# A change to a kernel

A Trainium2 kernel in raw Bass. Each change is traced through the code before it is run; then its result is given, and at the end why.

## The inputs

The reference program's inputs, by name, type and shape:

~~~text
x: float32 [1250, 512]
src: int32 [40000]
dst: int32 [40000]
edge_attr_128: float32 [40000, 128]
edge_weight: float32 [40000]
L0_gnn_wc: float32 [512, 512]
L0_gnn_wn: float32 [512, 512]
L0_gnn_bias: float32 [512]
L1_gnn_Wq: float32 [2, 512, 512]
L1_gnn_bq: float32 [2, 512]
L1_gnn_Wk: float32 [2, 512, 512]
L1_gnn_Wv: float32 [2, 512, 512]
L1_gnn_Wo: float32 [2, 512, 512]
L1_gnn_bo: float32 [2, 512]
L1_gnn_W1: float32 [2, 256, 512]
L1_gnn_b1: float32 [2, 256]
L1_gnn_W2: float32 [2, 512, 256]
L1_gnn_b2: float32 [2, 512]
L1_gnn_g1: float32 [2, 512]
L1_gnn_beta1: float32 [2, 512]
L1_gnn_g2: float32 [2, 512]
L1_gnn_beta2: float32 [2, 512]
L1_gnn_ln_g: float32 [512]
L1_gnn_ln_b: float32 [512]
L2_gnn_W: float32 [512, 512]
L2_gnn_b: float32 [512]
L3_gnn_W_edge: float32 [128, 512]
L3_gnn_b_edge: float32 [512]
L3_gnn_eps: float32 []
L3_gnn_W1: float32 [512, 1024]
L3_gnn_b1: float32 [1024]
L3_gnn_g1: float32 [1024]
L3_gnn_be1: float32 [1024]
L3_gnn_W2: float32 [1024, 512]
L3_gnn_b2: float32 [512]
L3_gnn_g2: float32 [512]
L3_gnn_be2: float32 [512]
L3_gnn_gA: float32 [512]
L3_gnn_bA: float32 [512]
L3_gnn_M1: float32 [512, 1024]
L3_gnn_M2: float32 [1024, 512]
L3_gnn_gB: float32 [512]
L3_gnn_bB: float32 [512]
~~~

## The kernel

This version passes the check below. Parts that the changes do not touch are left out, as marked.

~~~python
import collections
import concourse.bass as bass
from concourse import mybir
F32 = mybir.dt.float32
F32R = mybir.dt.float32r
F16 = mybir.dt.float16
BF16 = mybir.dt.bfloat16
I32 = mybir.dt.int32
U32 = mybir.dt.uint32
U16 = mybir.dt.uint16
ALU = mybir.AluOpType
ACT = mybir.ActivationFunctionType
AX = mybir.AxisListType.X
P = 128
N = 1250
D = 512
E = 40000
NB = -(-N // P)
NP = NB * P
KC = D // P
EC = 320
EP = E // EC
assert EP * EC == E and EP <= P
GT = 4
GE = GT * P
# ... lines 26 to 30 left out
NG = (E + NB * (GE - 1)) // GE
NT = NG * GT
NPAIR = NG + 2 * NB
NTX = NT + GT
assert NT <= 512 and NG % 4 == 0
H = 8
DH = D // H
HP = H // 2
FF = 256
LAYERS = 2
ED = 128
# ... lines 42 to 47 left out
class Steps:
    def __init__(self, nc, eng, sem):
        self.sem, self.eng, self.n = nc.alloc_semaphore(sem) if isinstance(sem, str) else sem, eng, 0
# ... lines 51 to 56 left out
class Region:
    times = collections.Counter()
    def __init__(self, nc, start, end):
        self.nc, self.at, self.end = nc, start, end
    def take(self, name, shape, dt):
        size = {F32: 4, F32R: 4, I32: 4, U32: 4, F16: 2, BF16: 2, U16: 2}[dt]
        for n in shape[1:]:
            size *= n
        Region.times[name] += 1
        again = f"_{Region.times[name]}" if Region.times[name] > 1 else ""
        t = self.nc.alloc_sbuf_tensor_at(name + again, shape, dt, offset=self.at)
        self.at += -(-size // 32) * 32
        assert self.at <= self.end, (name, self.at, self.end)
        return t
class Norm:
# ... lines 72 to 76 left out
    def stats(self, dve, me, b, *rows):
        for j, piece in enumerate(rows):
            me.mark(dve.bn_stats(self.pieces[:, b, j, :], piece))
        dve.wait_ge(me.sem, me.n)
        me.mark(dve.bn_aggr(self.mean_var[:, b, :], self.pieces[:, b, 0:len(rows), :]))
    def variance(self, dve, me, ready, first=0, end=None):
        dve.wait_ge(me.sem, me.n)
        dve.tensor_scalar(self.var[:, first:end], self.mean_var[:, first:end, 1], EPS, None, ALU.add).then_inc(ready, 1)
    def invert(self, dve, me, first=0, end=None):
        me.then(dve.reciprocal(self.dev[:, first:end], self.dev[:, first:end]))
    def affine(self, dve, me, b, rows, gain, shift):
        me.then(dve.scalar_tensor_tensor(rows, rows, self.mean_var[:, b, 0:1], gain, ALU.subtract, ALU.mult))
        return dve.scalar_tensor_tensor(rows, rows, self.dev[:, b:b + 1], shift, ALU.mult, ALU.add)
    def apply(self, dve, b, rows):
        return dve.tensor_scalar(rows, rows, self.mean_var[:, b, 0:1], self.dev[:, b:b + 1], ALU.subtract, ALU.mult)
def gate(eng, sem, value, passed):
    eng.wait_ge(sem, value)
    eng.sem_inc(passed, 1)
# ... lines 95 to 130 left out
PE_COLS = 168
PARTS = 5
SHOTS, UPDATE = 9, 4
def updates_to(column):
# ... lines 135 to 144 stand in the diff
        if n % 8 == 0 and i:
            pool.wait_ge(scattered[u], 128 * i)
        pool.indirect_dma_start(
            out=slots_dram, out_offset=bass.IndirectOffsetOnAxis(ap=edge_pos[:, c:c + 1], axis=0),
            in_=rec[:, c, :], in_offset=None, bounds_check=slots - 1, oob_is_err=False).then_inc(scattered[u], 16)
def sort_edges(nc, k, a):
    S = nc.alloc_semaphore
# ... lines 152 to 162 left out
    r = Region(nc, k.beta_end, k.acc_end)
# ... lines 164 to 175 left out
    slot_row, slot_tile, pos3 = r.take("slot_row", [P, EC], F32), r.take("slot_tile", [P, EC], F32), r.take("pos3", [P, EC], U32)
    ew_high, ew_low = r.take("ew_high", [P, EC], F32R), r.take("ew_low", [P, EC], F32R)
    rings = Region(nc, k.beta_end, k.beta_end + 4 * 512 * CLEARED)
    row_hot = rings.take("row_hot", [P, SHOTS, NT], F32R)
    col_hot = rings.take("col_hot", [P, SHOTS, P], BF16)
    col_part = rings.take("col_part", [P, SHOTS, PARTS, P], F32R)
# ... lines 182 to 204 left out
    with nc.Block() as block:
        T, THROUGH, AHEAD, M, PAIRS, FROM = range(6)
# ... lines 207 to 232 left out
        def _(pool):
            constants(pool, k, made)
            pool.iota(k.rec[:, :, 3], pattern=[[1, EC]], base=0, channel_multiplier=0,
                      allow_small_or_imprecise_dtypes=True).then_inc(id_made, 1)
            pool.wait_ge(id_made, 1)
            pool.wait_ge(columns_made, 1)
            pool.tensor_scalar(k.rec[:, :, 3], k.rec[:, :, 3], id_col[:, 1:2], None, ALU.add).then_inc(id_made, 1)
            pool.wait_ge(w_high_made, 1)
            pool.tensor_tensor(ew_low[:], ew_s[:], ew_high[:].bitcast(F32), ALU.subtract).then_inc(w_low_made, 1)
            pool.wait_ge(id_made, 2)
            pool.wait_ge(rec_copied, 2)
            pool.wait_ge(pos_ready, 1)
            pool.wait_ge(prefilled, 16)
            scatter_edges(pool, PE_COLS, pos3, k.rec, k.slots3_dram, P * NT, scattered)
            for u in range(2):
                pool.wait_ge(scattered[u], 16 * len([n for n in range(EC - PE_COLS) if n // 8 % 2 == u]))
            pool.wait_ge(placed, 1)
            pool.memset(acc_c[:, CLEARED - BY_DVE_LAST - BY_POOL:CLEARED - BY_DVE_LAST, :], 0.0)
        @block.vector
        def _(dve):
# ... lines 253 to 315 left out
            assert terms == NK3
# ... lines 317 to 324 left out
            def column(c):
                u = c % SHOTS
                if c >= SHOTS:
                    dve.wait_ge(cols_weighted, c - SHOTS + 1)
                dve.tensor_scalar(col_hot[0:EP, u, :], k.row128[0:EP, :], slot_row[0:EP, c:c + 1], None, ALU.is_equal).then_inc(cols_hot, 1)
                if c >= SHOTS:
                    dve.wait_ge(tile_placed, updates_to(c - SHOTS))
# ... lines 332 to 338 left out
            for c in range(SHOTS):
                column(c)
# ... lines 341 to 356 left out
            me.then(dve.tensor_reduce(group, reached[:], axis=AX, op=ALU.add))
            me.then(dve.tensor_tensor(group, group, k.part_of[:, 0:1], ALU.add))
            me.then(dve.tensor_scalar(of_pair[:, 0:1], group, float(NG), float(GT), ALU.min, ALU.mult))
            me.then(dve.tensor_scalar(group, group, float(NG), None, ALU.min))
# ... lines 361 to 386 left out
            me.then(dve.tensor_scalar(k.blk_f[:], k.groups_row[0:1, 0:NG], first_group[0:1, 1:2], None, ALU.is_ge))
            for b in range(2, NB):
                me.then(dve.scalar_tensor_tensor(k.blk_f[:], k.groups_row[0:1, 0:NG], first_group[0:1, b:b + 1], k.blk_f[:], ALU.is_ge, ALU.add))
# ... lines 390 to 393 left out
            for c in range(SHOTS, PE_COLS):
                column(c)
                n = dense_behind(c - DVE_BEHIND)
                if n is not None and NB <= n < 2 * NB:
# ... lines 398 to 421 left out
        def _(pe):
# ... lines 423 to 452 left out
            for n in range(FIRST_DENSE - 1):
                dense(n)
            sum_terms(0, 8)
            dense(FIRST_DENSE - 1)
            sum_terms(8, NK3).then_inc(pos_summed, 1)
            pe.wait_ge(pos_ready, 1)
            for c in range(PE_COLS):
                u = c % SHOTS
# ... lines 461 to 467 left out
                if n is not None and n < 2 * NB:
# ... lines 469 to 479 left out
        def _(act):
# ... lines 481 to 490 left out
            for n in range(FIRST_DENSE):
# ... lines 492 to 495 left out
            for c in range(PE_COLS):
                u = c % SHOTS
                act.wait_ge(cols_hot, c + 1)
                if c >= SHOTS:
                    act.wait_ge(tile_placed, updates_to(c - SHOTS))
# ... lines 501 to 503 left out
                if c >= ACT_BEHIND:
                    n = dense_behind(c - ACT_BEHIND)
                    if n is not None and n < NB:
# ... lines 507 to 511 left out
            for q, (part, to) in enumerate(zip(MOVED, (k.src_idx, k.slot_dst, k.id_idx))):
                act.wait_ge(merged, q + 1)
                act.copy(to[:], slots[:, :, part])
def edge_matrices(nc, k):
    S = nc.alloc_semaphore
# ... lines 517 to 524 left out
    with nc.Block() as block:
        @block.vector
        def _(dve):
            held = dve.alloc_register("pair_word")
            def load(turn):
                dve.reg_load(held, words[0:1, bass.ds(turn, 1)])
            def word_held():
                return dve.snap(held, min_val=0, max_val=2 ** 31 - 1)
            def group_at(word, shift):
                return ((word >> shift) & 127).with_bounds(min_val=0, max_val=NG), ((word >> shift + 7) & 3).with_bounds(min_val=0, max_val=2)
            def build(g, u, group, third):
                tile0, col = dve.snap(group * GT), dve.snap(third * C3)
                def of_tiles(values):
                    return values[:, bass.ds(tile0, GT)].unsqueeze(1).to_broadcast([P, P, GT])
                dve.tensor_tensor(hot_dst[:, u], k.row_of_each[:], of_tiles(k.slot3_dst), ALU.is_equal).then_inc(hots_built, 1)
                for j in range(GT):
# ... lines 541 to 543 left out
                    last = dve.tensor_scalar(hot_src[:, u, j, 0:C3], k.node_row[:, bass.ds(col, C3)], k.slot3_src[:, bass.ds(tile0 + j, 1)], None, ALU.is_equal)
                last.then_inc(hots_built, 1)
            def add(g, u, block_of, third, following=None):
                to = dve.snap(block_of * NP + third * C3)
                dve.wait_ge(added, g * 2 + 4)
                for c, acc in enumerate((acc_c, acc_a)):
                    dve.wait_ge(chunk_done, g * 2 + c + 5)
                    rows = acc[:, bass.ds(to, C3)]
                    dve.tensor_tensor(rows, k.bank[:, 2 * u + c, 0:C3], rows, ALU.add).then_inc(added, 1)
                    if c == 0 and following is not None:
                        load(following)
            def add_first(g, word):
                add(g, 0, (word >> 27).with_bounds(min_val=0, max_val=NB - 1), ((word >> 25) & 3).with_bounds(min_val=0, max_val=2))
            def add_second(g, word, following=None):
                add(g, 1, ((word >> 9) & 15).with_bounds(min_val=0, max_val=NB - 1), ((word >> 7) & 3).with_bounds(min_val=0, max_val=2), following)
            dve.sem_inc(added, 4)
            load(NPAIR // 2)
            build(0, 0, *group_at(word_held(), 0))
            load(0)
# ... lines 563 to 573 left out
        def _(act):
            with act.Fori(0, NPAIR // 2) as i:
                for u in range(2):
                    g = i * 2 + u
                    act.wait_ge(chunk_done, g * 2 + 2)
                    tile0 = act.value_load(k.tile0[0:1, bass.ds(g, 1)], min_val=0, max_val=NT)
                    act.wait_ge(hots_built, g * 2 + 1)
                    for j in range(GT):
                        for q in range(2):
                            last = act.activation(hot_rest[:, u, j, q, :], hot_dst[:, u, :, j], ACT.Copy, scale=k.slot_w[:, 1 + q, bass.ds(tile0 + j, 1)])
                    last.then_inc(weighted, 1)
        @block.tensor
        def _(pe):
            pe.sem_inc(chunk_done, 4)
            with pe.Fori(0, NPAIR // 2) as i:
                for u in range(2):
                    g = i * 2 + u
                    pe.wait_ge(hots_built, g * 2 + 2)
                    for c in range(2):
                        pe.wait_ge(added, g * 2 + c + 1)
                        for j in range(GT):
                            m = pe.matmul(k.bank[:, 2 * u + c, 0:C3], (hot_dst, hot_first)[c][:, u, :, j], hot_src[:, u, j, 0:C3],
                                          start=(j == 0), stop=(c == 0 and j == GT - 1))
                        if c:
                            pe.wait_ge(weighted, g + 1)
                            for j in range(GT):
                                for q in range(2):
                                    m = pe.matmul(k.bank[:, 2 * u + c, 0:C3], hot_rest[:, u, j, q, :], hot_src[:, u, j, 0:C3],
                                                  start=False, stop=(j == GT - 1 and q == 1))
                        m.then_inc(chunk_done, 1)
class Features:
    def __init__(self, nc, k, a):
# ... lines 606 to 640 stand in the diff
    x1t_done, x1t_copied, ids_made = S("x1t_transposed"), S("x1t_copied"), S("ids_made")
    counts_above, logs_made, logs_masked = S("counts_above"), S("logs_made"), S("logs_masked")
    GAMMAS, COUNTED = 6, 2
    ROWS = 3
    at_turned, at_copied, at_stored, deg_summed = S("at_turned"), S("at_copied"), [S(f"at_stored{u}") for u in range(ROWS)], S("deg_summed")
    at_rows = Region(nc, k.acc_end, ARENA_END).take("at_rows", [P, ROWS, NP], F32)
    r = Region(nc, k.acc_end - 4 * NB * NP, k.tail - 4 * KC * NP)
# ... lines 648 to 662 stand in the diff
                if s >= 2:
                    pe.wait_ge(at_copied, s - 1)
                for b in range(NB):
                    t = pe.transpose(k.bank[:, 4 * (s % 2) + b // 4, b % 4 * P:(b % 4 + 1) * P], k.acc_a[:, b, s * P:(s + 1) * P], k.ident[:])
# ... lines 667 to 690 left out
        def _(act):
            for s in range(NB):
                act.wait_ge(at_turned, s + 1)
                if s >= ROWS:
                    act.wait_ge(at_stored[s % ROWS], 16 * (s // ROWS))
                act.copy(at_rows[:, s % ROWS, 0:2 * 512].rearrange("p (b n) -> p b n", n=512), k.bank[:, 4 * (s % 2):4 * (s % 2) + 2, :])
                act.copy(at_rows[:, s % ROWS, 2 * 512:NP], k.bank[:, 4 * (s % 2) + 2, 0:NP - 2 * 512]).then_inc(at_copied, 1)
            for s in range(NB):
                act.wait_ge(counts_above, s + 1)
                act.activation(above[:, s % 2, :], above[:, s % 2, :], ACT.Ln).then_inc(logs_made, 1)
            act.wait_ge(var_ready, 1)
            act.sqrt(norm.dev[:], norm.var[:]).then_inc(dev_ready, 1)
            for b in range(NB):
                act.wait_ge(x1t_done, b + 1)
                act.copy(k.x1t[:, :, b * P:(b + 1) * P], k.bank[:, b % 4, :].rearrange("p (c n) -> p c n", c=KC)).then_inc(x1t_copied, 1)
        @block.vector
        def _(dve):
            me = Steps(nc, dve, "layer0_dve")
            dve.tensor_reduce(k.deg[:], k.acc_a[:], axis=AX, op=ALU.add).then_inc(deg_summed, 1)
            id_part = k.id_idx[:].bitcast(I32)
# ... lines 711 to 719 left out
            dve.tensor_copy(k.id_idx[:], number[:, 2, :]).then_inc(ids_made, 1)
            dve.wait_ge(ids_made, 1)
            dve.wait_ge(at_turned, NB)
            dve.wait_ge(deg_summed, 1)
            dve.tensor_reduce(of_source[:], k.acc_c[:].rearrange("p b n -> p n b"), axis=AX, op=ALU.add).then_inc(sources_summed, 1)
# ... lines 725 to 755 left out
        def _(sp):
            for s in range(NB):
                sp.wait_ge(at_copied, s + 1)
                sp.dma_start(k.at_dram[:, :, s, :].rearrange("b p n -> p b n"),
                             at_rows[:, s % ROWS, :].rearrange("p (b n) -> p b n", n=P)).then_inc(at_stored[s % ROWS], 16)
            for b in range(NB):
                sp.wait_ge(x1_ready, b + 1)
                sp.dma_start(k.x1_dram[b * P:(b + 1) * P, :], y[:, b, :]).then_inc(x1_stored, 16)
            sp.wait_ge(x1_stored, 16 * NB)
def exact(pe, to, left, right, chunks, arrive=None):
# ... lines 766 to 768 left out
        pe.matmul(to, left(0, c), right(0, c), start=(n == 0), stop=False)
        pe.matmul(to, left(0, c), right(1, c), start=False, stop=False)
        m = pe.matmul(to, left(1, c), right(0, c), start=False, stop=(n == len(chunks) - 1))
    return m
def turned(pe, k, bank, rows, j, n):
    for o in range(n):
        t = pe.transpose(k.bank[:, bank, o * P:(o + 1) * P], rows[:, o, j * P:(j + 1) * P], k.ident[:])
# ... lines 776 to 778 left out
def project(nc, k, a, l, at):
    S = at.sem
# ... lines 781 to 786 left out
    split, saved = S("qk_split"), S("qk_saved")
    r = Region(nc, at.temps, k.tail - 4 * KC * NP)
# ... lines 789 to 791 left out
    assert r_rows_a == at.wq_at
    rows_a = at.wq_rows
    w_a = Region(nc, at.wq_at + 4 * KC * D, k.tail - 4 * KC * NP).take("wqkv_a", [P, 2, KC, D], F32R)
# ... lines 795 to 798 left out
    rows, w_in = (rows_a, rows_b, rows_a), (w_b, w_a, w_a)
    at.tiles(at.temps, r_rows_a)
    with nc.Block() as block:
        @block.sync
        def _(sp):
            if l == 0:
                at.load_w(sp, rows_a, 0)
            at.load_w(sp, rows_b, 1)
            row = 0
            for v, n in ((a.L1_gnn_bq, KC), (a.L1_gnn_bo, KC), (a.L1_gnn_g1, KC), (a.L1_gnn_beta1, KC), (a.L1_gnn_b1, FF // P),
                         (a.L1_gnn_b2, KC), (a.L1_gnn_g2, KC), (a.L1_gnn_beta2, KC)):
                sp.dma_start(at.vec_rows[row:row + n, :], v[bass.ds(l, 1), :].rearrange("l (c p) -> (l c) p", p=P)).then_inc(v_loaded, 16)
                row += n
            sp.wait_ge(w_turned, KC)
            at.load_w(sp, rows_a, 2)
            for n in range(2 * HP):
                sp.wait_ge(split, n + 1)
                sp.dma_start(k.qk_dram[2 * (n // HP), n % HP], high[:, n % 2, :].bitcast(F32)).then_inc(saved, 16)
                sp.dma_start(k.qk_dram[2 * (n // HP) + 1, n % HP], low[:, n % 2, :].bitcast(F32)).then_inc(saved, 16)
                sp.wait_ge(saved, 32 * (n + 1))
            sp.wait_ge(w_turned, 3 * KC)
            at.load_tiles(sp, 0)
        @block.tensor
        def _(pe):
            def turn(j):
                pe.wait_ge(w_loaded[j], 16)
                for c in range(KC):
# ... lines 826 to 828 left out
                    turned(pe, k, n % 2, rows[j], c, KC).then_inc(w_turned, 1)
            turn(0)
            turn(1)
# ... lines 832 to 845 left out
            turn(2)
# ... lines 847 to 885 left out
        def _(dve):
# ... lines 887 to 902 left out
            for n in range(2 * HP):
                dve.wait_ge(q_copied if n < HP else k_copied, 3 * (n % HP) + 3)
                if n >= 2:
                    dve.wait_ge(saved, 32 * (n - 1))
# ... lines 907 to 917 left out
SCORES = 3 * THIRD
HALF = NB // 2
# ... lines 920 to 928 left out
def attend(nc, k, a, l, at, features):
    S = at.sem
# ... lines 931 to 936 left out
    AHEAD = 3
    p = r.take("p", [P, AHEAD, NP], F32)
    p_high = r.take("pt_high", [P, 3, HALF, 2 * P], F32R)
    p_low = Region(nc, at.low_tiles_end, k.tail - 4 * KC * NP).take("pt_low", [P, 3, HALF, 2 * P], F32R)
# ... lines 941 to 947 stand in the diff
    steps = BLOCKS + 2
    def thirds(rows):
        return rows[:, 0:SCORES].rearrange("p (c n) -> p c n", n=THIRD)
    UNITS = 2
    def unit(i):
        return flat[:, (4 + i % UNITS * 2) * 512:(4 + i % UNITS * 2) * 512 + HALF * P]
    def batch_rows(m):
        h, at0 = m // HALF, m % HALF * 2 * P
# ... lines 956 to 958 left out
    spread_all = Region(nc, at.val_start + 4 * NB * P, at.temps).take("inv_spread", [P, HP, NB, P], F32)
    def spread_inv(pair):
        return spread_all[:, pair, :, :]
# ... lines 962 to 968 stand in the diff
                if h >= 2:
                    sp.wait_ge(scored, place["scores", (h - 1) * NB - 1] + 1)
                at.load_tiles(sp, h)
            sp.wait_ge(half_done, 2 * HALF * (H - 1))
            at.load_wo(sp, 0)
        @block.tensor
        def _(pe):
# ... lines 976 to 996 left out
            def turn(n, u):
# ... lines 998 to 1002 left out
                for j in range(HALF):
                    t = pe.transpose(unit(i)[:, j * P:(j + 1) * P], p[:, n % AHEAD, (u * HALF + j) * P:(u * HALF + j + 1) * P], k.ident[:])
                t.then_inc(turned, 1)
            def values(m, u):
                h = m // HALF
# ... lines 1008 to 1011 left out
                for j in range(HALF):
                    v, slot = at.val[:, h, u * HALF + j, :], (2 * m + u) % 3
                    pe.matmul(to, v, p_high[:, slot, j, :], start=(u == 0 and j == 0), stop=False)
                    x = pe.matmul(to, v, p_low[:, slot, j, :], start=False, stop=(u == 1 and j == HALF - 1))
                x.then_inc(half_done, 1)
            following = iter(plan)
            for item in range(AHEAD):
                scores(next(following)[1])
            for n in range(steps):
                if n < BLOCKS:
                    turn(n, 0)
                if n + AHEAD < BLOCKS:
                    kind, i = next(following)
                    if kind == "spread":
                        spread(i)
                        kind, i = next(following)
                if n >= 2:
                    values((n - 2) // 2, n % 2)
                if n < BLOCKS:
                    turn(n, 1)
# ... lines 1032 to 1035 left out
        def _(act):
            def exp(n):
# ... lines 1038 to 1040 left out
                rows = p[:, n % AHEAD, 0:SCORES]
                act.activation(rows, rows, ACT.Exp, bias=bound[:, n % 4:n % 4 + 1], scale=-1.0,
# ... lines 1043 to 1067 left out
        def _(dve):
            me = Steps(nc, dve, at.sem("attend_dve"))
            def take(n):
                i = place["scores", n]
                dve.wait_ge(scored, i + 1)
                if n >= AHEAD:
                    dve.wait_ge(turned, 2 * (n - AHEAD) + 2)
                dve.tensor_tensor_reduce(out=thirds(p[:, n % AHEAD, :]), in0=k.bank[:, 0:3, 0:THIRD], in1=thirds(k.log_counts[:, n % NB, :]),
                                         scale=-1.0, scalar=-NEVER / 2, op0=ALU.add, op1=ALU.min, accum_out=bound[:, n % 4:n % 4 + 1]).then_inc(taken, 1)
# ... lines 1077 to 1081 left out
            def add(m):
                dve.wait_ge(rest_copied, m + 1)
                v0, _, rows, columns = batch_rows(m)
                dve.tensor_tensor(rows, k.bank[v0:v0 + DH, 3, columns], rest[v0:v0 + DH, :], ALU.add).then_inc(batch_added, 1)
# ... lines 1086 to 1090 left out
            def divide(pair):
                dve.wait_ge(batch_added, 2 * HALF * (pair + 1))
                i = place["spread", pair]
                dve.wait_ge(scored, i + 1)
                rows = at.agg[:, pair, :]
                dve.tensor_tensor(rows, rows, flat[:, 0:NP], ALU.mult).then_inc(taken, 1)
            dve.memset(p[:, :, SCORES:NP], 0.0).then_inc(pads_zeroed, 1)
            following = iter(plan)
            for item in range(AHEAD):
                take(next(following)[1])
            for n in range(steps):
                if n + AHEAD < BLOCKS:
                    kind, i = next(following)
                    if kind == "spread":
                        divide(i)
                        kind, i = next(following)
# ... lines 1107 to 1110 left out
                if n < BLOCKS:
                    low_part(n, 1)
                if n > 1 and n % (2 * NB) == 1:
                    invert(n // (2 * NB) - 1)
# ... lines 1115 to 1121 stand in the diff
    var_ready, dev_ready, x_ready = S("bn_var_ready"), S("bn_dev_ready"), S("bn_x_ready")
    r = Region(nc, at.wo_rows_end, at.wq_at)
    wo = r.take("wo_in", [P, KC, D], F32)
    w1 = r.take("w1_in", [P, KC, FF], F32)
    w2 = r.take("w2_in", [P, FF // P, D], F32)
    norm = Norm(nc, r, "bn", KC)
    scale, shift = r.take("bn_scale", [P, KC], F32), r.take("bn_shift", [P, KC], F32)
# ... lines 1129 to 1140 stand in the diff
                at.load_wo(sp, j)
            if following:
                following.load_w(sp, following.wq_rows, 0)
        @block.tensor
        def _(pe):
            def turn(first, end):
                for n, (j, c, o, to) in list(enumerate(turns))[first:end]:
# ... lines 1148 to 1151 left out
                    turned(pe, k, n % 2, rows[j], c, o).then_inc(w_turned, 1)
            def product(w, x, inputs, outputs, done, free, arrive=None, others=None):
                for n in range(3 * outputs):
                    o, c = n // 3, WIDE[n % 3]
                    if others and n == OTHERS:
                        turn(*others)
# ... lines 1158 to 1165 left out
            turn(0, KC)
# ... lines 1167 to 1174 left out
        def _(act):
            def copies(first, end):
                for n, (j, c, o, to) in list(enumerate(turns))[first:end]:
                    act.wait_ge(w_turned, n + 1)
                    act.copy(to, k.bank[:, n % 2, 0:o * P]).then_inc(w_copied, 1)
            def root(turn, o):
                act.wait_ge(var_ready, turn * KC + o + 1)
                act.sqrt(norm.dev[:, o:o + 1], norm.var[:, o:o + 1]).then_inc(dev_ready, 1)
            copies(0, KC)
            for o in range(KC):
                root(0, o)
                if o == 0:
                    copies(KC, len(turns))
            for n in range(3 * FP):
                act.wait_ge(h_done, n + 1)
                c = WIDE[n % 3]
                act.activation(hid[:, n // 3, c:c + C3], k.bank[:, 2 + n % 4, 0:C3], ACT.Relu,
                               bias=at.vec[:, at.B1 + n // 3:at.B1 + n // 3 + 1]).then_inc(h_copied, 1)
            for o in range(KC):
                root(1, o)
        @block.vector
        def _(dve):
            me = Steps(nc, dve, at.sem("finish_dve"))
            def add_and_norm(done, added, bias, gain, beta, turn):
                def normalise(o):
                    dve.wait_ge(dev_ready, turn * KC + o + 1)
# ... lines 1201 to 1220 left out
def layer_state(nc, k, a, l):
    at = Names()
    def sem(name):
        return nc.alloc_semaphore(f"{name}_{l}")
    at.sem, at.l = sem, l
    at.BO, at.G1, at.BETA1, at.B1, at.B2, at.G2, at.BETA2, at.NV = 4, 8, 12, 16, 18, 22, 26, 30
    r = Region(nc, k.layers_start, k.tail - 4 * KC * NP)
    at.vec_rows = r.take("vec_rows", [at.NV, P], F32)
    at.vec = r.take("vec", [P, at.NV], F32)
    at.bq = r.take("bq8", [P, KC], F32)
    at.agg = Region(nc, r.at, k.tail).take("agg_t", [P, HP, NP], F32)
    at.agg_end = r.at + 4 * HP * NP
    at.val_start = r.at + 4 * NP
    r = Region(nc, at.val_start, k.tail - 4 * KC * NP)
    at.val = r.take("val", [P, H, NB, P], F32R)
    at.temps = r.at
    by_parity = at.val[:].rearrange("p (h u) b n -> p h u b n", u=2)
    at.val_high = lambda u: by_parity[:, :, u, :, u * DH:(u + 1) * DH]
    at.val_low = lambda u: by_parity[:, :, u, :, (1 - u) * DH:(2 - u) * DH]
    at.loaded = [[sem(f"tile{u}{j}_loaded") for j in range(6)] for u in range(2)]
    def tiles(start, low_start):
        r = Region(nc, start, low_start)
        at.keys, at.queries = r.take("keys", [P, 2, NP], F32R), r.take("queries", [P, 2, NP], F32R)
        at.tiles_end, at.low_tiles_start = r.at, low_start
        r = Region(nc, low_start, k.tail - 4 * KC * NP)
        at.queries_low = r.take("queries_low", [P, 2, NP], F32R)
        at.low_tiles_end = r.at
    def load_tiles(sp, h):
        u, pair = h % 2, h // 2
        rows = slice(DH * u, DH * (u + 1))
        for j, (to, kind) in enumerate(((at.keys[0:DH, u, :], 2), (at.keys[DH:P, u, :], 3),
                                        (at.queries[0:DH, u, :], 0), (at.queries[DH:P, u, :], 0),
                                        (at.queries_low[0:DH, u, :], 1), (at.queries_low[DH:P, u, :], 1))):
            sp.dma_start(to.bitcast(F32), k.qk_dram[kind, pair, rows, :]).then_inc(at.loaded[u][j], 16)
    at.tiles, at.load_tiles = tiles, load_tiles
    at.wo_loaded = [sem(f"wo12_loaded{j}") for j in range(3)]
    def wo_rows(start):
        r = Region(nc, at.agg_end, start)
        small = [r.take(f"wo12_rows{j}", [P, n, m], F32) for j, n, m in ((1, FF // P, D), (2, KC, FF))]
        r = Region(nc, start, k.tail - 4 * KC * NP)
        at.wo_rows = [r.take("wo12_rows0", [P, KC, D], F32)] + small
        at.wo_rows_end = r.at
    def load_wo(sp, j):
        w = (a.L1_gnn_Wo, a.L1_gnn_W1, a.L1_gnn_W2)[j]
        sp.dma_start(at.wo_rows[j][:], w[bass.ds(at.l, 1), :, :].rearrange("l (o p) i -> p (l o) i", p=P)).then_inc(at.wo_loaded[j], 16)
    at.wo_rows_at, at.load_wo = wo_rows, load_wo
    at.wq_at = at.temps + 2 * 4 * 2 * NP + 2 * 4 * KC * NP
    at.wq_rows = Region(nc, at.wq_at, k.tail - 4 * KC * NP).take("wqkv_rows_a", [P, KC, D], F32)
    at.w_loaded = [sem(f"wqkv_loaded{j}") for j in range(3)]
    def load_w(sp, rows, j):
        w = (a.L1_gnn_Wq, a.L1_gnn_Wk, a.L1_gnn_Wv)[j]
        sp.dma_start(rows[:], w[bass.ds(l, 1), :, :].rearrange("l (o p) i -> p (l o) i", p=P)).then_inc(at.w_loaded[j], 16)
    at.load_w = load_w
    return at
def layer1(nc, k, a, features):
    states = [layer_state(nc, k, a, l) for l in range(LAYERS)]
# ... lines 1277 to 1283 stand in the diff
    S = nc.alloc_semaphore
    m.w_loaded, m.eps_loaded, m.got_e = S("we_loaded"), S("eps_loaded"), [S(f"got_e{u}") for u in range(ERING)]
    m.w_split, m.one_set, m.eps_added = S("we_split"), S("one_set"), S("eps_added")
    r = Region(nc, k.tail - 4 * KC * NP, k.tail)
    m.ea = r.take("edge_got", [P, ERING, GT, ED], F32)
    m.we = r.take("w_edge", [ED, D], F32)
    m.w_high, m.w_low = r.take("w_edge_high", [ED, D], F32R), r.take("w_edge_low", [ED, D], F32R)
    m.minus_r = r.take("minus_ident_r", [P, P], F32R)
    m.one, m.one_eps = r.take("one", [P, 1], F32), r.take("one_eps", [P, 1], F32)
    m.features = k.features_dram.rearrange("g p n -> (g p) n")
    def load(sp, g, r):
        sp.dma_start(m.ea[:, r].rearrange("p j n -> p (j n)"),
                     m.features[bass.ds(g * P, P), :]).then_inc(m.got_e[r], 16)
    m.load = load
    return m
def layer2(nc, k, a, messages):
    S = nc.alloc_semaphore
# ... lines 1301 to 1310 left out
    r = Region(nc, k.x3_end, k.tail - 4 * KC * NP)
# ... lines 1312 to 1323 left out
    r = Region(nc, k.tail, ARENA_END)
    raw, weights = r.take("at_raw", [P, TILES, NB, P], F32), r.take("at", [P, TILES, 2, NB, P], F32R)
    h_high = r.take("h_high", [P, NB, D], F32R)
    with nc.Block() as block:
        @block.sync
        def _(sp):
# ... lines 1330 to 1343 left out
            for b in range(NB):
                if b >= TILES:
                    sp.wait_ge(at_low_made, b - TILES + 1)
                if b == 4:
                    for r in range(ERING):
                        messages.load(sp, r, r)
# ... lines 1350 to 1355 left out
        def _(pool):
            pool.wait_ge(rows_loaded[0], 16)
            for b in range(NB):
                for n, (first, _) in enumerate(BATCHES):
                    if b == first:
                        pool.wait_ge(x1_loaded[n], 16)
                pool.tensor_tensor(x[:, b, :], x[:, b, :], shift[:], ALU.add).then_inc(x1b_ready, 1)
            pool.wait_ge(rows_loaded[2], 16)
            for b in range(NB):
                pool.wait_ge(x2_ready, b + 1)
                pool.tensor_tensor(x[:, b, :], z[:, b, :], bias[:], ALU.add).then_inc(x2b_ready, 1)
            pool.wait_ge(rows_loaded[3], 16)
            for b in range(NB):
                pool.wait_ge(x3_ready, b + 1)
                pool.tensor_tensor(z[:, b, :], x[:, b, :], b_edge[:], ALU.add).then_inc(table_ready, 1)
# ... lines 1371 to 1514 left out
XRING = 4
# ... lines 1516 to 1520 left out
def edge_messages(nc, k, a, messages):
    S = nc.alloc_semaphore
# ... lines 1523 to 1525 left out
    hot_ready, summed, agg_added, apart = S("hot_ready"), S("msgs_summed"), S("agg_added"), S("rows_apart")
    r = Region(nc, k.agg_end, k.tail - 4 * KC * NP)
# ... lines 1528 to 1536 left out
    with nc.Block() as block:
        @block.sync
        def _(sp):
            for g in range(ERING, ERING + NG % ERING):
                sp.wait_ge(turned_e, g - ERING + 1)
                messages.load(sp, g, g % ERING)
            with sp.Fori(0, (NG - ERING) // ERING) as i:
                for v in range(ERING):
                    g = NG % ERING + ERING + v
                    sp.wait_ge(turned_e, i * ERING + g - ERING + 1)
                    messages.load(sp, i * ERING + g, g % ERING)
        @block.gpsimd
        def _(pool):
            for g in range(NG):
                for j in range(GT):
                    t = g * GT + j
                    if g >= XRING:
                        pool.wait_ge(added_x, 2 * GT + t - XRING * GT + 1)
                    pool.indirect_dma_start(out=xg[:, g % XRING, j, :], out_offset=None, in_=k.table_dram,
                                            in_offset=bass.IndirectOffsetOnAxis(ap=k.src_idx[:, t:t + 1], axis=0)).then_inc(got_x[g % XRING], 16)
        @block.tensor
        def _(pe):
            def turn(g, v):
# ... lines 1560 to 1609 left out
        def _(act):
# ... lines 1611 to 1620 left out
            def apart_from(g, u, j):
                act.activation(distance[:, u, j, :], k.row128f[:], ACT.Abs, bias=k.slot_dst[:, bass.ds(g * GT + j, 1)], scale=-1.0).then_inc(apart, 1)
            def relu(i, u, first=False, last=False, rest=None):
# ... lines 1624 to 1626 left out
                for j in range(GT):
                    act.wait_ge(added_x, g * GT + 2 * GT + j + 1)
                    act.activation(whole[:] if is_whole(u, j) else high[:, u, j, :], msg[:, j, :], ACT.Relu).then_inc(relu_done, 1)
                    if j == 0:
                        act.wait_ge(apart, g * GT + GT)
# ... lines 1632 to 1656 left out
        def _(dve):
# ... lines 1658 to 1662 left out
            def add_sum(g, u):
# ... lines 1664 to 1666 left out
                rows = agg[:, bass.ds(to, D)]
                dve.tensor_tensor(rows, k.bank[:, 6 + u, :], rows, ALU.add).then_inc(agg_added, 1)
            def group(g, u, r, got, pairs, first=False, sums=True):
                dve.wait_ge(got_x[r], got * (16 * GT))
# ... lines 1671 to 1699 left out
    S = nc.alloc_semaphore
# ... lines 1701 to 1716 left out
    for n, (_, end) in enumerate(BATCHES):
# ... lines 1718 to 1723 left out
        def _(sp):
            for c in range(KC):
                sp.dma_start(raw[:, c, :], a.L3_gnn_W1[c * P:(c + 1) * P, :]).then_inc(w_loaded[c], 16)
            for j, v in enumerate((a.L3_gnn_g1, a.L3_gnn_be1)):
                sp.dma_start(vec_rows[2 * KC * j:2 * KC * (j + 1), :], v.rearrange("(c p) -> c p", p=P)).then_inc(vec_loaded, 16)
            sp.dma_start(bias[:], row_of(a.L3_gnn_b1)).then_inc(bias_loaded, 16)
        @block.gpsimd
        def _(pool):
            for c in (0, 2):
                pool.wait_ge(w_high, c + 1)
                pool.tensor_tensor(w[:, 1, c, :], raw[:, c, :], w[:, 0, c, :].bitcast(F32), ALU.subtract).then_inc(w_low[0], 1)
# ... lines 1735 to 1768 left out
        def _(act):
            for b in range(NB):
                if b >= 2 and b % 2 == 0:
                    c = b // 2 - 1
                    act.wait_ge(w_loaded[c], 16)
                    act.copy(w[:, 0, c, :], raw[:, c, :]).then_inc(w_high, 1)
                act.wait_ge(h_turned, b + 1)
                act.copy(k.wide_t[:, b, 0, 0:KC, :], k.bank[:, b % 4, :].rearrange("p (c n) -> p c n", c=KC)).then_inc(h_high, 1)
            for n, (batch, c) in enumerate(turns):
                first, end = BATCHES[batch]
                if c == 0:
                    act.wait_ge(var_ready, batch + 1)
                    act.sqrt(norm.dev[:, first:end], norm.var[:, first:end]).then_inc(dev_ready, 1)
                act.wait_ge(turned_z, n + 1)
                if n >= 2:
                    act.wait_ge(gelu_low, n - 1)
                wide_of = (end - first) * P
                act.activation(gelu[:, n % 2, 0:wide_of], k.bank[:, n % 4, 0:wide_of], ACT.Gelu, bias=vec[:, 2 * KC + c:2 * KC + c + 1], scale=vec[:, c:c + 1])
                act.activation(k.wide_t[:, first:end, 0, c, :], k.bank[:, n % 4, 0:wide_of].rearrange("p (b n) -> p b n", n=P), ACT.Gelu,
                               bias=vec[:, 2 * KC + c:2 * KC + c + 1], scale=vec[:, c:c + 1]).then_inc(gelu_high, 1)
# ... lines 1789 to 1834 left out
def finish_model(nc, k, a, out):
    S = nc.alloc_semaphore
# ... lines 1837 to 1854 left out
    rows_at = r.at
    rows = [r.take(f"row32_{j}", [P, D], F32) for j in range(3)]
    r.at = rows_at + 4 * (NB - 8) * 2 * KC * P
# ... lines 1858 to 1894 left out
    with nc.Block() as block:
        @block.sync
        def _(sp):
            def load(to, matrix, j, sem):
                sp.dma_start(to[:, 2 * j:2 * j + 2, :], matrix[2 * j * P:2 * (j + 1) * P, :].rearrange("(c p) n -> p c n", p=P)).then_inc(sem, 16)
            for j in range(KC):
                load(raw, a.L3_gnn_W2, j, w_loaded[j])
            for row, v in zip(rows, (a.L3_gnn_b2, a.L3_gnn_g2, a.L3_gnn_be2)):
# ... lines 1903 to 1912 left out
            for j in range(KC):
                load(m2_raw, a.L3_gnn_M2, j, m2_loaded[j])
# ... lines 1915 to 1923 left out
        def _(pool):
            for b in range(NB):
                if b == 4:
                    for c in range(KC):
                        pool.wait_ge(m1_high, c + 1)
                        pool.tensor_tensor(m1[:, 1, c, :], m1_raw[:, c, :], m1[:, 0, c, :].bitcast(F32), ALU.subtract).then_inc(m1_low, 1)
                pool.wait_ge(gelu_done[0], b + 1)
                pool.tensor_tensor(y[:, b, :], y[:, b, :], k.x3[:, b, :], ALU.add).then_inc(x3_added[0], 1)
            for j in range(KC):
                pool.wait_ge(m2_high, j + 1)
                pool.tensor_tensor(w[:, 1, 2 * j:2 * j + 2, :], m2_raw[:, 2 * j:2 * j + 2, :], w[:, 0, 2 * j:2 * j + 2, :].bitcast(F32), ALU.subtract).then_inc(m2_low, 1)
            pool.wait_ge(last_rows_loaded, 32)
            for b in range(NB):
                pool.wait_ge(x3_added[0], b + 1)
                pool.tensor_tensor(k.x3[:, b, :], k.x3[:, b, :], shift_b[:], ALU.add).then_inc(x3_added[1], 1)
        @block.tensor
        def _(pe):
# ... lines 1941 to 1943 left out
            def turn(b):
# ... lines 1945 to 1966 left out
            for b in range(NB):
# ... lines 1968 to 1970 left out
                if b in (6, 7):
                    turn(2 * b - 12)
                    turn(2 * b - 11)
            for kind, n in order:
                if kind == "turn" and n >= 4:
                    turn(n)
# ... lines 1977 to 1989 left out
        def _(act):
# ... lines 1991 to 1997 left out
            for kind, n in order:
# ... lines 1999 to 2014 left out
                elif kind == "turn":
# ... lines 2016 to 2040 left out
        def _(dve):
            me = Steps(nc, dve, "finish_model_dve")
            def first_norm(which, span, step):
                first, end = span
                norm, banks = norms[which][0], (tuple(range(8)), last_banks)[which]
                for b in range(first, end):
                    dve.wait_ge(done[which], b + 1)
                    dve.tensor_tensor(y[:, b, :], k.bank[:, banks[b % 8], :], y[:, b, :] if which else rows[0][:], ALU.add).then_inc(added[which], 1)
# ... lines 2049 to 2053 left out
                for b in range(first, end):
                    if which:
                        dve.wait_ge(x3_added[1], b + 1)
                    gain, shift = (gain_b[:], k.x3[:, b, :]) if which else (rows[1][:], rows[2][:])
# ... lines 2058 to 2076 left out
            dve.wait_ge(rows_loaded, 16 * len(rows))
            for kind, n in order:
# ... lines 2079 to 2082 left out
                elif kind == "turn":
# ... lines 2084 to 2101 left out
def program(nc, a, out):
# ... lines 2103 to 2108 left out
    k.features_dram = nc.dram_tensor("features_dram", (NG, P, GT * ED), F32).ap()
# ... lines 2110 to 2115 left out
    k.blk = r.take("blk", [1, NG], I32)
    k.slot_dst = r.take("slot_dst", [P, NT], F32)
    k.src_idx = r.take("src_idx", [P, NT], U32)
    k.deg = r.take("deg", [P, NB], F32)
    k.deg_end = k.late_start = r.at
    k.id_idx = r.take("id_idx", [P, NT], U32)
    k.layers_start = r.at
    k.before = r.take("before", [P, P], F32)
# ... lines 2124 to 2133 left out
    k.rec_at = r.at
# ... lines 2135 to 2139 left out
    k.tile0, k.words, k.blk_f = r.take("tile0", [1, NPAIR], I32), r.take("words", [1, NPAIR // 2 + 1, 2], U16), r.take("blk_f", [1, NG], F32)
    k.beta_end = r.at
# ... lines 2142 to 2144 left out
    k.tail = ARENA_END - 2 * 2 * NB * NP
    r = Region(nc, k.tail, ARENA_END)
    k.log_counts = r.take("log_counts", [P, NB, NP], F32)
    k.x1t = nc.alloc_sbuf_tensor_at("x1t", [P, KC, NP], F32, offset=k.tail - 4 * KC * NP)
    used = nc.snapshot_sems()
    features = Features(nc, k, a)
# ... lines 2151 to 2157 stand in the diff
    nc.clear_and_free_semaphores(nc.allocated_since(used))
    nc.all_engine_barrier()
    r = Region(nc, k.late_start, ARENA_END)
# ... lines 2161 to 2172 left out
_INS = ["x", "src", "dst", "edge_attr_128", "edge_weight", "L0_gnn_wc", "L0_gnn_wn", "L0_gnn_bias",
# ... lines 2174 to 2192 left out
~~~

## The check

Each version is built for the chip and then run in the instruction-level simulator with its race detector on. The run must end, and the outputs must be finite and agree with the reference within bounds. A version can fail by a data race, a semaphore race, a deadlock, NaN or inf, wrong values, a read of memory that it has not written, or a refusal by the build. The simulator fills memory that was never written with NaN and refuses most reads of bytes that still belong to an earlier tile.

## Change 1, to the kernel above

~~~diff
--- before.py
+++ after.py
@@ -135,10 +135,11 @@
     return column // UPDATE + 1
 DENSE, FIRST_DENSE = 3, 4
 def dense_behind(column):
-    if column < SHOTS:
-        return FIRST_DENSE + column
-    n = FIRST_DENSE + SHOTS - 1 + (column - SHOTS + 1) // 4
-    return n if (column - SHOTS + 1) % 4 == 0 and n <= 2 * NB else None
+    early, apart = SHOTS - 1, 7
+    if column <= early:
+        return FIRST_DENSE + column // 3 if column % 3 == 2 else None
+    n = FIRST_DENSE + early // 3 + (column - early) // apart
+    return n if (column - early) % apart == 0 and n <= 2 * NB else None
 def scatter_edges(pool, first, edge_pos, rec, slots_dram, slots, scattered):
     for n, c in enumerate(range(first, EC)):
         i, u = n // 16, n // 8 % 2
@@ -606,35 +607,35 @@
         S = nc.alloc_semaphore
         self.k, self.a = k, a
         self.staged, self.passed = S("ids_staged"), S("features_passed")
-        self.got, self.saved = [S(f"features_got{u}") for u in range(2)], S("features_saved")
-    def places(self, r, where, groups):
-        self.ids = r.take("ids" + where, [P, groups * GT], U32)
-        self.rows = r.take("feature_rows" + where, [P, 2, GT * ED], F32)
-    def gather(self, pool, first, groups, turn, l=None):
+        self.got, self.saved = [S(f"features_got{u}") for u in range(FRING)], S("features_saved")
+    def places(self, nc, ids_at, rows_at):
+        self.ids = ids_at.take("ids", [P, LAYER_GROUPS * GT], U32)
+        self.rows = rows_at.take("feature_rows", [P, FRING, GT * ED], F32)
+    def gather(self, pool, l):
         k, ids, rows = self.k, self.ids, self.rows
-        def of(n, a_layer):
-            return n if l is None else l * a_layer + n
+        first, ahead = l * LAYER_GROUPS, FRING // 2
+        end = first + LAYER_GROUPS
         def load(g):
             for j in range(GT):
-                pool.indirect_dma_start(out=rows[:, g % 2, j * ED:(j + 1) * ED], out_offset=None, in_=self.a.edge_attr_128,
-                                        in_offset=bass.IndirectOffsetOnAxis(ap=ids[:, (g - first) * GT + j:(g - first) * GT + j + 1], axis=0)).then_inc(self.got[g % 2], 16)
-        pool.tensor_copy(ids[:], k.id_idx[:, bass.ds(of(first * GT, LAYER_GROUPS * GT), groups * GT)]).then_inc(self.staged, 1)
-        gate(pool, self.staged, of(turn, 2), self.passed)
-        load(first)
-        for g in range(first, first + groups):
-            u = g % 2
-            if g > first:
-                gate(pool, self.saved, of(16 * g, 16 * LAYER_GROUPS), self.passed)
-            if g + 1 < first + groups:
-                load(g + 1)
-            gate(pool, self.got[u], of(16 * GT * (g // 2 + 1), 16 * GT * LAYER_GROUPS // 2), self.passed)
-            pool.dma_start(k.features_dram[bass.ds(of(g, LAYER_GROUPS), 1), :, :].rearrange("g p n -> (g p) n"), rows[:, u, :]).then_inc(self.saved, 16)
-        gate(pool, self.saved, of(16 * (first + groups), 16 * LAYER_GROUPS), self.passed)
-LAYER_GROUPS = 40
-ATTEND_GROUPS = 32
-FIRST_GROUPS = NG - LAYERS * LAYER_GROUPS
-assert FIRST_GROUPS % 2 == 0 and LAYER_GROUPS % 2 == 0 and ATTEND_GROUPS % 2 == 0
-def layer0(nc, k, features):
+                t = (g - first) * GT + j
+                pool.indirect_dma_start(out=rows[:, g % FRING, j * ED:(j + 1) * ED], out_offset=None, in_=self.a.edge_attr_128,
+                                        in_offset=bass.IndirectOffsetOnAxis(ap=ids[:, t:t + 1], axis=0)).then_inc(self.got[g % FRING], 16)
+        pool.tensor_copy(ids[:], k.id_idx[:, first * GT:end * GT]).then_inc(self.staged, 1)
+        gate(pool, self.staged, l + 1, self.passed)
+        for g in range(first, first + ahead):
+            load(g)
+        for g in range(first, end):
+            if g + ahead < end:
+                if g >= ahead:
+                    gate(pool, self.saved, 16 * (g + ahead - FRING + 1), self.passed)
+                load(g + ahead)
+            gate(pool, self.got[g % FRING], 16 * GT * (g // FRING + 1), self.passed)
+            pool.dma_start(k.features_dram[g, :, :], rows[:, g % FRING, :]).then_inc(self.saved, 16)
+        gate(pool, self.saved, 16 * end, self.passed)
+LAYER_GROUPS = NG // LAYERS
+FRING = 4
+assert LAYERS * LAYER_GROUPS == NG and LAYER_GROUPS % FRING == 0
+def layer0(nc, k):
     S = nc.alloc_semaphore
     gamma_done, y_done, sources_summed, sources_counted = S("gamma_done"), S("y0_done"), S("sources_summed"), S("sources_counted")
     var_ready, dev_ready, x1_ready, x1_stored = S("var0_ready"), S("dev0_ready"), S("x1_ready"), S("x1_stored")
@@ -648,15 +649,10 @@
     inv = r.take("inv0", [P, NB], F32)
     norm = Norm(nc, r, "norm0", NB)
     of_source, above = r.take("of_source", [P, NP], F32), r.take("counts_above", [P, 2, NP], F32)
-    features.places(Region(nc, k.rec_at, k.beta_end), "0", FIRST_GROUPS)
     r = Region(nc, ARENA_END - 4 * 3 * NP, ARENA_END)
     dst_part, bits, number = r.take("dst_part", [P, NT], I32), r.take("part_bits", [P, 4, NT], I32), r.take("part_numbers", [P, 3, NT], F32)
     y = k.alpha
     with nc.Block() as block:
-        @block.gpsimd
-        def _(pool):
-            pool.wait_ge(ids_made, 1)
-            features.gather(pool, 0, FIRST_GROUPS, 1)
         @block.tensor
         def _(pe):
             for s in range(NB):
@@ -941,7 +937,7 @@
     rest = r.take("pv_rest", [P, 2 * P], F32)
     bound = r.take("bound", [P, 4], F32)
     sums, inv = r.take("sums", [P, 2, NB, 2], F32), r.take("inv_s", [P, 2, NB, 2], F32)
-    features.places(r, "1", ATTEND_GROUPS)
+    features.places(nc, Region(nc, at.low_tiles_end + 4 * 3 * HALF * 2 * P, k.tail - 4 * KC * NP), r)
     flat = k.bank[:].rearrange("p b n -> p (b n)")
     plan = score_plan()
     place = {item: i for i, item in enumerate(plan)}
@@ -962,7 +958,7 @@
     with nc.Block() as block:
         @block.gpsimd
         def _(pool):
-            features.gather(pool, FIRST_GROUPS, ATTEND_GROUPS, 2, l)
+            features.gather(pool, l)
         @block.sync
         def _(sp):
             for h in range(1, H):
@@ -1115,7 +1111,7 @@
                 if n + AHEAD < BLOCKS:
                     take(i)
             divide(HP - 1)
-def finish_layer(nc, k, a, l, at, features, following):
+def finish_layer(nc, k, a, l, at, following):
     S = at.sem
     w_loaded, rows, w_turned, w_copied = at.wo_loaded, at.wo_rows, S("wo12_turned"), S("wo12_copied")
     o_done, o_added, f_done, f_added, h_done, h_copied = S("o_done"), S("o_added"), S("f_done"), S("f_added"), S("h_done"), S("h_copied")
@@ -1129,12 +1125,8 @@
     hid = r.take("hidden", [P, FF // P, NP], F32)
     FP = FF // P
     OTHERS = 4
-    features.places(r, "2", LAYER_GROUPS - ATTEND_GROUPS)
     turns = [(0, c, KC, wo[:, c, :]) for c in range(KC)] + [(1, c, FP, w1[:, c, :]) for c in range(KC)] + [(2, c, KC, w2[:, c, :]) for c in range(FP)]
     with nc.Block() as block:
-        @block.gpsimd
-        def _(pool):
-            features.gather(pool, FIRST_GROUPS + ATTEND_GROUPS, LAYER_GROUPS - ATTEND_GROUPS, 3, l)
         @block.sync
         def _(sp):
             for j in (1, 2):
@@ -1277,7 +1269,7 @@
     for l, at in enumerate(states):
         project(nc, k, a, l, at)
         attend(nc, k, a, l, at, features)
-        finish_layer(nc, k, a, l, at, features, states[l + 1] if l + 1 < LAYERS else None)
+        finish_layer(nc, k, a, l, at, states[l + 1] if l + 1 < LAYERS else None)
 ERING = 4
 def message_weights(nc, k):
     m = Names()
@@ -2151,7 +2143,7 @@
     used_by_edges = nc.snapshot_sems()
     sort_edges(nc, k, a)
     edge_matrices(nc, k)
-    layer0(nc, k, features)
+    layer0(nc, k)
     nc.clear_and_free_semaphores(nc.allocated_since(used_by_edges))
     nc.all_engine_barrier()
     layer1(nc, k, a, features)
~~~

### Trace

1. The hunks in order.
 - `dense_behind`: new schedule of dense products against sort columns; touches the dense PSUM ring through PE, ACT and DVE.
 - `Features`: `got` grows to four semaphores and `saved` stays one. `rows` gets `FRING` = 4 slots, and `ids` has 44*4 = 176 columns. `gather` now loads two groups ahead.
 - `layer0`: `places` and the pool block go.
 - `attend`: `ids` moves behind the low tiles, `rows` stays in `r`, and the call becomes `features.gather(pool, l)`.
 - `finish_layer`: gather and `places` go.
 - `layer1` and `program`: arguments follow.

2. Constants. NB = 10 and NG = (40000 + 5110)//512 = 88, so `LAYER_GROUPS` = 44 and 44 % 4 = 0; both asserts hold. Layer 0 covers groups 0..43 and layer 1 covers 44..87, so every row of `features_dram` is written. `layer1` unrolls in Python, so `l` is an integer and plain slices are legal.

3. Does `dense_behind` skip or repeat a product? Early columns 2, 5, 8 give 4, 5, 6. Column 15 gives 6 + 1 = 7, column 22 gives 8, and column 36 gives 10. Column 99 gives 19 and column 106 gives 20 = 2*NB. Products 0..3 come from `dense(n)` before the loop, so 4..19 appear once each, inside `PE_COLS` = 168. ACT guards with `c >= ACT_BEHIND`. DVE takes only n >= 10, so a negative column, which yields at most 3, selects nothing there.

4. Can the wider spacing deadlock the three-deep dense ring? Formerly n and n+3 lay 3 columns apart early and 12 later; now they lie 9 and 21 apart. The evacuation of n-3 therefore comes further ahead of its reuse relative to the columns. The lag constants and the waits inside `dense` are left out. The printed lines show no new cycle.

5. Removed blocks. The pool block in `layer0` carried `pool.wait_ge(ids_made, 1)`. The new reader of `k.id_idx` runs in `attend`, after `nc.all_engine_barrier()` in `program`. DVE still waits on `ids_made` for itself. The gather removed from `finish_layer` wrote only its own groups, now written in `attend`.

6. Space in `attend`. `p_low` is 4*3*5*256 = 15360 bytes, exactly the offset `4 * 3 * HALF * 2 * P` added to `at.low_tiles_end`, so `ids` (704 bytes) begins right after it. In `r`, `rows` is 4*512*4 = 8192 bytes against 512 + 4096 before. The printed tiles are 15360 + 15360 + 1024 + 32 + 160 + 160 = 32096, plus 8192 = 40288. If `r` runs from `tiles_end` (temps + 20480) to `wq_at` (temps + 61440) it has 40960, leaving 672. Lines 931 to 936, which open `r`, are left out, as is the value of `ARENA_END`. Nothing printed overflows.

7. Staging of ids. `tensor_copy` increments `staged` once per layer and `gate(pool, self.staged, l + 1, ...)` waits for 1, then 2. Earlier gathers that read `ids` have been awaited through `got`. This orders both the cross-core reading of `ids` and its rewrite.

8. The `got` waits. Group g increments `got[g % 4]` by 4*16 = 64. At g = 0, groups 0, 1, 2 are loaded and the wait is `got[0]` >= 64; group 4, the next on that semaphore, is loaded only at g = 2. At g = 43 the wait is `got[3]` >= 704 = 64*11, everything issued on it. At g = 44 it is `got[0]` >= 768, with 12 loads issued there. Each wait needs all increments issued so far on its semaphore, so no other increment can fill it.

9. The `saved` waits. Before `load(g + 2)`, which overwrites slot (g + 2) % 4, the save of group g - 2 must have read that slot. The line is `gate(pool, self.saved, 16 * (g + ahead - FRING + 1), self.passed)`, that is 16*(g - 1).
 - g = 0: `load(2)`, no gate; save 0 is issued, `saved` can reach 16.
 - g = 1: `load(3)`, no gate; save 1 is issued, `saved` can reach 32.
 - g = 2: gate at 16, then `load(4)` into slot 0, which save 0 reads. Saves 0 and 1 may both be in flight.

 Can save 1 help to meet that 16? Each save is one `pool.dma_start` that adds 16 to the same semaphore, and no instruction between save 0 and save 1 waits for `saved`.

10. Does the queue order them? The Trainium skill's DMA page says that a DMA's 16 engines post their increments independently, and that two in-flight DMAs sharing one semaphore let the later one's early increments fill the earlier one's count. It also says that the same queue gives no completion order between two DMAs. So 16 can consist, for instance, of 10 increments of save 0 and 6 of save 1, while six engines have not finished save 0. `load(4)` would then write slot 0 under a transfer still reading it.

11. Does a later line close this? The wait on `got[1]` at g = 1 concerns loads, not saves. `passed` is incremented by the pool itself after the wait and carries no information about which save landed. Middle trip g = 20: gate at 304 with saves 0..19 issued (320), so the last two can again mix. g = 41: gate at 640 with 656 issued, the same. At layer 1, g = 44 and g = 45 are safe: the first follows `saved` >= 704, and the second's gate at 704 was already met. At g = 46 the gate is 720 with 736 issued, open again.

12. Contrast with the removed form: it gated on `16 * g` when exactly g saves had been issued, so it asked for every increment. The end gate `16 * end` still does. The other ring store, `at_stored[s % ROWS]`, has one semaphore per slot. Only the new deeper ring asks for a proper part of the increments outstanding on one DMA semaphore.

13. Weighing. The schedule, ids, space and `got` counts close as far as they are printed. The `saved` gate is an under-determined wait on every schedule in which two saves are issued ahead of it, from g = 2 in the first layer. The slot overwrite it should guard is the resulting data hazard, but the wait itself is met first. The forecast is a semaphore race on `features_saved` in the first `attend`; the remaining doubt is whether the checker counts pool-queue stores as completing in order.

Verdict before the run: it fails with a semaphore race (chance of passing: 25 in 100).

### Result

The version failed with a semaphore race.

~~~text
SemaphoreRace: Pool (I-6398) waits for semaphore $106 features_saved >= 16, which can be met by Pool (I-6381) (incremented it to 16) and also by Pool (I-6396) (incremented it to 32): on hardware the wait may pass after either.
~~~

## Trying a fix

Steps 9 and 10 found it: I-6398 is the gate at 16, I-6381 and I-6396 are saves 0 and 1 on `features_saved`. Consecutive saves need separate semaphores. Two by parity suffice, since save g - 1 alone may overlap save g - 2; the end gate must count both.

~~~diff
--- before.py
+++ after.py
@@ -608,5 +608,5 @@
         self.k, self.a = k, a
         self.staged, self.passed = S("ids_staged"), S("features_passed")
-        self.got, self.saved = [S(f"features_got{u}") for u in range(FRING)], S("features_saved")
+        self.got, self.saved = [S(f"features_got{u}") for u in range(FRING)], [S(f"features_saved{u}") for u in range(FRING // 2)]
     def places(self, nc, ids_at, rows_at):
         self.ids = ids_at.take("ids", [P, LAYER_GROUPS * GT], U32)
@@ -628,9 +628,10 @@
             if g + ahead < end:
                 if g >= ahead:
-                    gate(pool, self.saved, 16 * (g + ahead - FRING + 1), self.passed)
+                    gate(pool, self.saved[g % ahead], 16 * (g // ahead), self.passed)
                 load(g + ahead)
             gate(pool, self.got[g % FRING], 16 * GT * (g // FRING + 1), self.passed)
-            pool.dma_start(k.features_dram[g, :, :], rows[:, g % FRING, :]).then_inc(self.saved, 16)
-        gate(pool, self.saved, 16 * end, self.passed)
+            pool.dma_start(k.features_dram[g, :, :], rows[:, g % FRING, :]).then_inc(self.saved[g % ahead], 16)
+        for u in range(ahead):
+            gate(pool, self.saved[u], 16 * (end // ahead), self.passed)
 LAYER_GROUPS = NG // LAYERS
 FRING = 4
~~~

At g = 2 the gate asks 16 of `saved[0]`, which only save 0 has raised; at g = 46 it asks 368 = 16 * 23, all saves of that parity so far. The end gates ask 352 and 704 of each. One more semaphore is allocated, and every in-flight save has its own. The remaining risk is a second fault hidden in left-out lines: the `wo_rows` placement against the larger `rows`, or the dense schedule. It weighs less than the exact counts. Chance of passing: 85 in 100.

The patched version passed the check.

The run confirms the count on two semaphores; it was not run on a chip. The patch cures the fault and keeps loading two groups ahead. "every in-flight save has its own" is false at a layer's tail: no gate runs at g = 42 and 43, so saves 40 and 42 can be in flight together on `saved[0]`. The end gate's full count covers them. The risk at `wo_rows` was a guess at left-out lines.

## Why change 1 failed

The rule is the one that the Trainium skill's DMA page gives: the engines of a DMA finish independently, so two DMAs in flight on one semaphore can mix increments, and one queue does not order their completion. Before the change, the gate asked for `16 * g` with exactly g stores issued, so the full count protected the slot.

A chip could be harmed only if `load(4)` moves bytes of slot 0 on another engine than store 0 does, and so overwrites them while store 0 still reads them; the trace does not show that it does. Within one ring, a later packet's write follows an earlier packet's read, but nothing orders the packets of the two DMAs across engines. Not run.

The trace in hindsight. The trace's forecast was right, and steps 9 and 10 decided it. The trips in step 11 recount correctly (304 of 320, 640 of 656, 720 of 736).

Step 12 is false where it says "The other ring store": `project` also stores from a two-slot ring (`high[:, n % 2, :]`) on the single semaphore `saved`. Its slot is guarded by `dve.wait_ge(saved, 32 * (n - 1))`, which can ask for less than is issued, since pair n - 1 may be in flight; so "Only the new deeper ring" does not hold for wait values below the total issued either. That wait is safe because `sp.wait_ge(saved, 32 * (n + 1))` follows each pair and asks for everything issued, so the uncounted increments come after the counted ones.

Step 4 rested on the left-out waits of `dense`, and step 6 on a guess about where `r` opens. The patched version keeps both pieces of code and passed, which settles them for the simulator. The doubt closing step 13 is settled: the checker does not count pool-queue stores as completing in order.

To carry over. When a DMA ring is deepened so that a second store is issued before the first is awaited, compare each wait value with the total that can already be issued on that semaphore; a smaller value on a shared semaphore, unless an earlier wait already covered it, identifies no particular store, so either the stores that can be in flight at such a wait get separate semaphores, or the wait asks for the full total.
